# A change to a kernel

A Trainium2 kernel in Tile. Each change is traced through the code before it is run; then its result is given, and at the end why.

## The inputs

From the reference program:

~~~python
kernel_name = 'mk_xattn_ffn_d1_seqx_r4_750c02'
~~~

The reference program's inputs, by name, type and shape:

~~~text
x: float32 [16, 128, 512]
ctx_2048: float32 [16, 128, 512]
L0_xattn_w_in: float32 [384, 128]
L0_xattn_b_in: float32 [384]
L0_xattn_w_out: float32 [128, 128]
L0_xattn_b_out: float32 [128]
L0_xattn_w_ct: float32 [128, 128]
L0_xattn_b_ct: float32 [128]
L0_ffn_Wr: float32 [16, 512]
L0_ffn_bias: float32 [16]
L0_ffn_Wg: float32 [16, 512, 256]
L0_ffn_Wu: float32 [16, 512, 256]
L0_ffn_Wd: float32 [16, 256, 512]
L0_ffn_sWg: float32 [512, 256]
L0_ffn_sWu: float32 [512, 256]
L0_ffn_sWd: float32 [256, 512]
~~~

## The kernel

This version passes the check below.

~~~python
import heapq
import itertools
from contextlib import ExitStack
import concourse.bass as bass
import concourse.tile as tile
from concourse import mybir
from concourse.masks import make_identity
from concourse._compat import with_exitstack
F32 = mybir.dt.float32
F32R = mybir.dt.float32r
BF16 = mybir.dt.bfloat16
I32 = mybir.dt.int32
AF = mybir.ActivationFunctionType
ALU = mybir.AluOpType
AX = mybir.AxisListType
PSUM = bass.MemoryType.PSUM
P = 128
BAND = 64
HEADS = 8
TOPK = 2
MASK = -1e30
LN_EPS = 1e-5
W_EPS = 1e-9
CAPACITY = (512, 448, 416, 384, 352, 320, 320, 288, 272, 256, 256, 256, 224, 208, 192, 160)
@with_exitstack
def xattn_moe_kernel(
    ctx: ExitStack,
    tc: tile.TileContext,
    x: bass.AP,
    enc: bass.AP,
    w_inT: bass.AP,
    b_in: bass.AP,
    w_outT: bass.AP,
    b_out: bass.AP,
    w_ct: bass.AP,
    b_ct: bass.AP,
    wrT: bass.AP,
    r_bias: bass.AP,
    Wg: bass.AP,
    Wu: bass.AP,
    Wd: bass.AP,
    sWg: bass.AP,
    sWu: bass.AP,
    sWd: bass.AP,
    out: bass.AP,
):
    nc = tc.nc
    V = nc.vector
    N, E, T = x.shape
    assert E == P and T == 4 * P
    D = E // HEADS
    B = BAND
    NB = T // B
    NP = HEADS // 2
    SCALE = 1.0 / D**0.5
    NX, H, I = Wg.shape
    HC, IC = H // P, I // P
    GR = 4
    NG = N // GR
    ROWS = N * P
    WX = H + 4
    CAPS = CAPACITY
    NT = [-(-c // P) for c in CAPS]
    NTM = max(NT)
    FAR = float(1 << 20)
    parts = [(0, 0), (0, 1), (0, 2), (1, 0), (1, 1), (2, 0)]
    NS = len(parts) * D
    const = ctx.enter_context(tc.tile_pool(name="const", bufs=1))
    f2 = ctx.enter_context(tc.tile_pool(name="f2", bufs=2))
    yp = ctx.enter_context(tc.tile_pool(name="yp", bufs=3))
    fp = ctx.enter_context(tc.tile_pool(name="fp", bufs=1))
    raws = ctx.enter_context(tc.tile_pool(name="raw", bufs=4))
    wa = ctx.enter_context(tc.tile_pool(name="wa", bufs=1))
    early = ctx.enter_context(ExitStack())
    sk = early.enter_context(tc.tile_pool(name="sk", bufs=1))
    ap = early.enter_context(tc.tile_pool(name="ap", bufs=4))
    xp = early.enter_context(tc.tile_pool(name="xp", bufs=5))
    dr = ctx.enter_context(tc.tile_pool(name="dr", bufs=1, space=bass.MemoryType.DRAM))
    dr2 = ctx.enter_context(tc.tile_pool(name="dr2", bufs=2, space=bass.MemoryType.DRAM))
    xrows = dr.tile([ROWS, WX], F32, tag="xrows", name="xrows")
    def f32(t):
        return t.bitcast(F32)
    acc = {}
    def load_x(n):
        acc[n] = xp.tile([P, T], F32, tag="x", name=f"x{n}")
        nc.sync.dma_start(acc[n], x[n])
    wi = const.tile([P, 3 * E], F32, tag="wi", name="wi")
    wo = const.tile([P, E], F32, tag="wo", name="wo")
    wc = const.tile([P, E], F32, tag="wc", name="wc")
    wr = const.tile([P, HC, NX], F32, tag="wr", name="wr")
    bin_ = const.tile([P, 3], F32, tag="bin", name="bin")
    bo = const.tile([P, 1], F32, tag="bo", name="bo")
    bc = const.tile([P, 1], F32, tag="bc", name="bc")
    rb = const.tile([P, NX], F32, tag="rb", name="rb")
    load_x(0)
    nc.scalar.dma_start(wi, w_inT)
    nc.scalar.dma_start(bin_, b_in.rearrange("(k p) -> p k", p=P))
    nc.scalar.dma_start(wo, w_outT)
    nc.scalar.dma_start(wc, w_ct)
    nc.scalar.dma_start(bo, b_out.rearrange("(p k) -> p k", k=1))
    nc.scalar.dma_start(bc, b_ct.rearrange("(p k) -> p k", k=1))
    nc.scalar.dma_start(wr, wrT.rearrange("(c p) e -> p c e", p=P))
    nc.scalar.dma_start(rb, r_bias.partition_broadcast(P))
    ident = const.tile([P, P], F32, tag="ident", name="ident")
    make_identity(nc, ident)
    identb = const.tile([P, P], BF16, tag="identb", name="identb")
    V.tensor_copy(identb, ident)
    keep = const.tile([P, 2, B], F32, tag="keep", name="keep")
    nc.gpsimd.memset(keep, 1.0)
    for g in range(2):
        rows = slice(B * g, B * (g + 1))
        nc.gpsimd.affine_select(
            out=keep[rows, 0, :], in_=keep[rows, 0, :], compare_op=ALU.is_ge, fill=0.0,
            base=0, pattern=[[1, B]], channel_multiplier=-1,
        )
        nc.gpsimd.affine_select(
            out=keep[rows, 1, :], in_=keep[rows, 1, :], compare_op=ALU.is_ge, fill=0.0,
            base=0, pattern=[[-1, B]], channel_multiplier=1,
        )
    hide = const.tile([P, 2, B], BF16, tag="hide", name="hide")
    V.tensor_scalar(hide, keep, -1.0, -MASK, ALU.add, ALU.mult)
    onesb = const.tile([P, 2 * D], F32, tag="onesb", name="onesb")
    V.memset(onesb, 0.0)
    for g in range(2):
        V.memset(onesb[B * g : B * (g + 1), D * g : D * (g + 1)], 1.0)
    rank = const.tile([P, NX], F32, tag="rank", name="rank")
    iota = const.tile([P, NX], F32, tag="iota", name="iota")
    for k in range(NX):
        nc.gpsimd.memset(rank[:, k : k + 1], float(NX - k))
        nc.gpsimd.memset(iota[:, k : k + 1], float(k))
    mhalf = const.tile([P, N], F32, tag="mhalf", name="mhalf")
    nc.gpsimd.memset(mhalf, -0.5)
    upper = const.tile([P, P], BF16, tag="upper", name="upper")
    nc.gpsimd.memset(upper, 1.0)
    nc.gpsimd.affine_select(
        out=upper, in_=upper, compare_op=ALU.is_gt, fill=0.0,
        base=0, pattern=[[1, P]], channel_multiplier=-1,
    )
    ones = const.tile([P, P], BF16, tag="ones", name="ones")
    nc.gpsimd.memset(ones, 1.0)
    numi = const.tile([P, P], I32, tag="numi", name="numi")
    nc.gpsimd.iota(numi, pattern=[[1, P]], base=0, channel_multiplier=0)
    nums = const.tile([P, P], F32, tag="nums", name="nums")
    V.tensor_copy(nums, numi)
    pidi = const.tile([P, 1], I32, tag="pidi", name="pidi")
    nc.gpsimd.iota(pidi, pattern=[[0, 1]], base=0, channel_multiplier=1)
    pid = const.tile([P, 1], F32, tag="pid", name="pid")
    V.tensor_copy(pid, pidi)
    tok = const.tile([P, N], F32, tag="tok", name="tok")
    tile1 = const.tile([P, TOPK, N], F32, tag="tile1", name="tile1")
    jp = const.tile([P, NTM], F32, tag="jp", name="jp")
    for n in range(N):
        V.tensor_scalar(tok[:, n : n + 1], pid, float(P * n), None, ALU.add)
        nc.gpsimd.memset(tile1[:, :, n : n + 1], float(n + 1))
    for j in range(NTM):
        V.tensor_scalar(jp[:, j : j + 1], pid, float(P * j), None, ALU.add)
    trash = const.tile([P, NTM], F32, tag="trash", name="trash")
    V.tensor_scalar(trash, jp, float(ROWS), None, ALU.add)
    stack = const.tile([2 * NX, NX], F32, tag="stack", name="stack")
    make_identity(nc, stack[0:NX, :])
    nc.sync.dma_start(stack[NX : 2 * NX, :], stack[0:NX, :])
    wr2 = const.tile([P, HC, 2 * NX], F32R, tag="wr2", name="wr2")
    cnt = const.tile([P, NX], F32, tag="cnt", name="cnt")
    hot0 = const.tile([P, NX], F32, tag="hot0", name="hot0")
    e0 = const.tile([P, 1], F32, tag="e0", name="e0")
    e0i = const.tile([P, 1], I32, tag="e0i", name="e0i")
    mv1 = const.tile([P, N, 2], F32, tag="mv1", name="mv1")
    mv2 = const.tile([P, N, 2], F32, tag="mv2", name="mv2")
    rs1 = const.tile([P, N], F32, tag="rs1", name="rs1")
    rs2 = const.tile([P, N], F32, tag="rs2", name="rs2")
    def stats(src, mv, rs, n):
        s6 = f2.tile([P, 6], F32, tag="st", name="st")
        V.bn_stats(s6, src)
        V.bn_aggr(mv[:, n, :], s6)
        yield 0.7
        one = slice(n, n + 1)
        nc.gpsimd.tensor_scalar(rs[:, one], mv[:, n, 1:2], LN_EPS, None, ALU.add)
        nc.gpsimd.tensor_tensor(rs[:, one], rs[:, one], mhalf[:, 0:1], ALU.pow)
    def normalise(dst, src, mv, rs, n):
        V.tensor_scalar(dst, src, mv[:, n, 0:1], rs[:, n : n + 1], ALU.subtract, ALU.mult)
    pool = {}
    WN = HC * I
    def load(k, *mats):
        raw = [raws.tile([P, WN], F32, tag="raw", name=f"raw{k}_{j}") for j in range(3)]
        for t, w in zip(raw, mats):
            nc.sync.dma_start(t.rearrange("p (c i) -> p c i", i=w.shape[-1]), w)
        return raw
    def load_dyn(k, ap):
        v = nc.values_load(
            ap, engines=(mybir.EngineType.SP,), min_val=0, max_val=NX - 1,
            skip_runtime_bounds_check_because="the number of an expert: a sum over a one-hot row",
        )
        return load(
            k, Wg[bass.ds(v, 1)].rearrange("o (c p) i -> p (o c) i", p=P),
            Wu[bass.ds(v, 1)].rearrange("o (c p) i -> p (o c) i", p=P),
            Wd[bass.ds(v, 1)].rearrange("o (c p) h -> p (o c) h", p=P),
        )
    def split_w(pool, k, raw, engines):
        hi = pool.tile([P, 3 * WN], F32R, tag="whi", name=f"whi{k}")
        lo = pool.tile([P, 3 * WN], F32R, tag="wlo", name=f"wlo{k}")
        for j in range(3):
            s = slice(WN * j, WN * (j + 1))
            nc.scalar.copy(hi[:, s], raw[j])
            engines[j].tensor_tensor(lo[:, s], raw[j], f32(hi[:, s]), ALU.subtract)
        return hi, lo
    def views(w):
        return (
            w[:, 0:WN].rearrange("p (c i) -> p c i", c=HC),
            w[:, WN : 2 * WN].rearrange("p (c i) -> p c i", c=HC),
            w[:, 2 * WN :].rearrange("p (c h) -> p c h", c=IC),
        )
    def turn(px, hi, lo, src, m, cols):
        for c in range(HC):
            nc.tensor.transpose(px[:, c, 0:m], src[0:m, P * c : P * (c + 1)], ident[0:m, 0:m])
        yield 0.7
        nc.scalar.copy(hi[:, :, cols], px[:, :, 0:m])
        yield 0.7
        V.tensor_tensor(lo[:, :, cols], px[:, :, 0:m], f32(hi[:, :, cols]), ALU.subtract)
    live = {}
    def weave(*processes):
        queue = [(at, i, p) for i, (at, p) in enumerate(processes)]
        heapq.heapify(queue)
        serial = itertools.count(len(queue))
        while queue:
            at, i, p = heapq.heappop(queue)
            for wait in p:
                if isinstance(wait, (int, float)):
                    heapq.heappush(queue, (at + wait, i, p))
                    break
                heapq.heappush(queue, (at, next(serial), wait))
    def up(name, bank, w, x, n, h, after=None):
        whi, wlo = views(w[0]), views(w[1])
        xhi, xlo = x
        hhi, hlo = h
        for i in range(IC):
            ic = slice(P * i, P * (i + 1))
            ps = []
            for j in range(2):
                ps.append(bank(f"gu{name}_{i}_{j}")[:, 0:n])
                steps = [(a, b, c) for c in range(HC) for a, b in ((whi, xhi), (whi, xlo), (wlo, xhi))]
                for s, (a, b, c) in enumerate(steps):
                    nc.tensor.matmul(
                        ps[j], a[j][:, c, ic], b[:, c, 0:n], start=(s == 0), stop=(s == len(steps) - 1)
                    )
                    if s % 4 == 3:
                        yield 0.9
                if j == 0:
                    ht = pool["x"].tile([P, T], F32, tag="h", name=f"h{name}_{i}")[:, 0:n]
                    silu = nc.scalar.activation(ht, ps[0], AF.Silu)
                    if after is not None:
                        with tc.issue_after(silu.ins):
                            after()
            V.tensor_tensor(ht, ht, ps[1], ALU.mult)
            yield 0.7
            nc.scalar.copy(hhi[:, i, 0:n], ht)
            yield 0.7
            V.tensor_tensor(hlo[:, i, 0:n], ht, f32(hhi[:, i, 0:n]), ALU.subtract)
    def new_h(name):
        return (
            pool["x"].tile([P, IC, T], F32R, tag="hhi", name=f"hhi{name}"),
            pool["x"].tile([P, IC, T], F32R, tag="hlo", name=f"hlo{name}"),
        )
    def down(py, w, h, lo, m):
        whi, wlo = views(w[0])[2], views(w[1])[2]
        hhi, hlo = h
        steps = [(a, b, i) for i in range(IC) for a, b in ((hhi, whi), (hhi, wlo), (hlo, whi))]
        for s, (a, b, i) in enumerate(steps):
            nc.tensor.matmul(
                py[0:m, :], a[:, i, lo : lo + m], b[:, i, :],
                start=(s == 0), stop=(s == len(steps) - 1),
            )
    def clear():
        zero = yp.tile([P, H], F32, tag="y", name="zero")
        nc.gpsimd.memset(zero, 0.0)
        for j in range(NTM):
            nc.sync.dma_start(out[ROWS + P * j : ROWS + P * (j + 1), :], zero)
        yield 1.0
    hot = fp.tile([P, TOPK, N, NX], F32, tag="hot", name="hot")
    place = fp.tile([P, 2, TOPK, N], F32, tag="place", name="place")
    sel = fp.tile([P, N, NX], BF16, tag="sel", name="sel")
    run = fp.tile([P, N + 1, NX], BF16, tag="run", name="run")
    tag4 = fp.tile([P, N, 4], F32, tag="tag4", name="tag4")
    table = fp.tile([P, 2, NX * NTM], F32, tag="table", name="table")
    V.memset(run[:, 0, :], 0.0)
    def over(t, shape, axis):
        if len(t.shape) == 2 and axis == 1:
            t = t.rearrange("p (o e) -> p o e", o=1)
        elif len(t.shape) == 2:
            t = t.rearrange("p (n o) -> p n o", o=1)
        return t.to_broadcast(shape)
    def route(b, bank, xhi, xlo):
        g0 = slice(GR * b, GR * (b + 1))
        S3 = [P, GR, NX]
        pl = bank(f"pl{b}")
        for c in range(HC):
            nc.tensor.matmul(pl[0 : 2 * NX], wr2[:, c, :], xhi[:, c, :], start=(c == 0), stop=False)
            nc.tensor.matmul(
                pl[0 : 2 * NX], wr2[:, c, :], xlo[:, c, :], start=False, stop=(c == HC - 1)
            )
        yield 2.0
        lt = pool["x"].tile([2 * NX, GR * P], F32, tag="lt", name=f"lt{b}")
        nc.scalar.copy(lt, pl[0 : 2 * NX])
        yield 1.0
        pt = bank(f"pt{b}")[:, 0 : GR * NX].rearrange("p (n e) -> p n e", n=GR)
        for i in range(GR):
            nc.tensor.matmul(pt[:, i, :], lt[:, P * i : P * (i + 1)], stack, start=True, stop=True)
        yield 1.0
        def wide(name, dt=F32):
            return f2.tile(S3, dt, tag=name, name=f"{name}{b}")
        def thin(name, dt=F32):
            return f2.tile([P, GR], dt, tag=name, name=f"{name}{b}")
        lg, pb, key, tmp = wide("lg"), wide("pb"), thin("key"), wide("tmp")
        val = [thin("val0"), thin("val1")]
        tot = thin("tot")
        rankb = over(rank, S3, 1)
        V.tensor_tensor(lg, pt, over(rb, S3, 1), ALU.add)
        V.tensor_reduce(tot, lg, AX.X, ALU.max)
        V.tensor_tensor(lg, lg, over(tot, S3, 2), ALU.subtract)
        yield 0.5
        nc.scalar.activation(pb, lg, AF.Exp)
        yield 0.8
        V.tensor_reduce(tot, pb, AX.X, ALU.add)
        V.reciprocal(tot, tot)
        V.tensor_tensor(pb, pb, over(tot, S3, 2), ALU.mult)
        for k in range(TOPK):
            yield 0.4
            V.tensor_reduce(val[k], pb, AX.X, ALU.max)
            V.tensor_tensor(tmp, pb, over(val[k], S3, 2), ALU.is_equal)
            V.tensor_tensor(tmp, tmp, rankb, ALU.mult)
            yield 0.4
            V.tensor_reduce(key, tmp, AX.X, ALU.max)
            V.tensor_tensor(hot[:, k, g0, :], rankb, over(key, S3, 2), ALU.is_equal)
            if k == 0:
                V.tensor_scalar(tag4[:, g0, 1], key, -1.0, float(NX), ALU.mult, ALU.add)
                V.scalar_tensor_tensor(pb, hot[:, 0, g0, :], -2.0, pb, ALU.mult, ALU.add)
        yield 0.4
        V.tensor_tensor(tot, val[0], val[1], ALU.add)
        V.tensor_scalar(tot, tot, W_EPS, None, ALU.add)
        V.reciprocal(tot, tot)
        for k in range(TOPK):
            V.tensor_tensor(tag4[:, g0, 2 + k], val[k], tot, ALU.mult)
        V.tensor_copy(tag4[:, g0, 0], tok[:, g0])
        nc.sync.dma_start(
            xrows[P * GR * b : P * GR * (b + 1), H:].rearrange("(n p) w -> p n w", p=P),
            tag4[:, g0, :],
        )
        yield 0.4
        V.tensor_tensor(sel[:, g0, :], hot[:, 0, g0, :], hot[:, 1, g0, :], ALU.add)
        for n in range(GR * b, GR * (b + 1)):
            nc.gpsimd.tensor_tensor(run[:, n + 1, :], run[:, n, :], sel[:, n, :], ALU.add)
        yield 2.0
        pp = bank(f"pp{b}")[:, 0 : GR * NX].rearrange("p (n e) -> p n e", n=GR)
        nc.tensor.matmul(pp, upper, sel[:, g0, :], start=True, stop=False)
        nc.tensor.matmul(pp, ones, run[:, g0, :], start=False, stop=True)
        yield 0.6
        pos = f2.tile([P, TOPK, GR], F32, tag="pos", name=f"pos{b}")
        posi = f2.tile([P, TOPK, GR], I32, tag="posi", name=f"posi{b}")
        pari = f2.tile([P, 2, TOPK, GR], I32, tag="pari", name=f"pari{b}")
        for k in range(TOPK):
            V.tensor_tensor(tmp, hot[:, k, g0, :], pp, ALU.mult)
            V.tensor_reduce(pos[:, k, :], tmp, AX.X, ALU.add)
        yield 0.4
        V.tensor_copy(posi, pos)
        V.tensor_scalar(pari[:, 0], posi, 7, None, ALU.logical_shift_right)
        V.tensor_scalar(pari[:, 1], posi, P - 1, None, ALU.bitwise_and)
        for j in range(2):
            V.tensor_copy(place[:, j, :, g0], pari[:, j])
        row1 = pool["x"].tile([P, TOPK, GR, P], BF16, tag="row1", name=f"row1_{b}")
        til1 = f2.tile([P, TOPK, GR, NTM], F32, tag="til1", name=f"til1_{b}")
        both = pool["x"].tile([P, TOPK, GR, 2, NX * NTM], BF16, tag="both", name=f"both{b}")
        one = pool["x"].tile([P, GR, NX, NTM], F32, tag="one", name=f"one{b}")
        for k in range(TOPK):
            yield 0.6
            V.tensor_tensor(
                row1[:, k], over(nums, [P, GR, P], 1), over(place[:, 1, k, g0], [P, GR, P], 2),
                ALU.is_equal,
            )
            V.tensor_tensor(
                til1[:, k], over(iota[:, 0:NTM], [P, GR, NTM], 1),
                over(place[:, 0, k, g0], [P, GR, NTM], 2), ALU.is_equal,
            )
            yield 0.6
            V.tensor_tensor(
                one,
                hot[:, k, g0, :].rearrange("p n (e o) -> p n e o", o=1).to_broadcast([P, GR, NX, NTM]),
                til1[:, k].rearrange("p n (o j) -> p n o j", o=1).to_broadcast([P, GR, NX, NTM]),
                ALU.mult,
            )
            yield 0.6
            flat = one.rearrange("p n e j -> p n (e j)")
            V.tensor_tensor(
                both[:, k, :, 0, :], flat, over(tile1[:, k, g0], [P, GR, NX * NTM], 2), ALU.mult
            )
            V.tensor_scalar(both[:, k, :, 1, :], flat, pid, None, ALU.mult)
        yield 1.5
        ptab = bank(f"tab{b}")[:, 0 : 2 * NX * NTM]
        for s in range(TOPK * GR):
            nc.tensor.matmul(
                ptab, row1.rearrange("p k n r -> p (k n) r")[:, s, :],
                both.rearrange("p k n t c -> p (k n) (t c)")[:, s, :],
                start=(s == 0), stop=(s == TOPK * GR - 1),
            )
        yield 1.2
        flat = table.rearrange("p t c -> p (t c)")
        if b == 0:
            V.tensor_copy(flat, ptab)
        else:
            V.tensor_tensor(flat, ptab, flat, ALU.add)
    pool["x"] = early.enter_context(tc.tile_pool(name="ax", bufs=1))
    a1 = early.enter_context(tc.tile_pool(name="a1", bufs=1))
    a2 = early.enter_context(tc.tile_pool(name="a2", bufs=2))
    ps_s = early.enter_context(tc.tile_pool(name="ps_s", bufs=4, space=PSUM))
    ps_o = early.enter_context(tc.tile_pool(name="ps_o", bufs=1, space=PSUM))
    ps_m = early.enter_context(tc.tile_pool(name="ps_m", bufs=2, space=PSUM))
    def exp_ln():
        nc.scalar.preload_act_table_set("natural_log_exp_and_others")
    LATE = 3
    xts = {
        (b, i): dr.tile([P, HC * GR * P], F32, tag=f"xt{-b}_{i}", name=f"xt{-b}_{i}")
        for b in range(-LATE, 0) for i in range(2)
    }
    exp_ln()
    NST = 3
    qst, kst = {}, {}
    for i in (1, 2, 0):
        qst[i] = sk.tile([P, HEADS, T], BF16, tag=f"q{i}", name=f"qst{i}")
        kst[i] = sk.tile([P, HEADS, T], BF16, tag=f"k{i}", name=f"kst{i}")
    vbs = [sk.tile([P, NB, NP, 2 * D], F32, tag=f"v{i}", name=f"vb{i}") for i in range(2)]
    for t in kst.values():
        for i in range(2):
            nc.sync.dma_start(
                t[NS + i : NS + i + 1].rearrange("o h (a c) -> o (h a) c", c=P),
                ones[0 : HEADS * T // P, :],
            )
    for t in vbs:
        for g in range(2):
            nc.gpsimd.memset(t[B * g : B * (g + 1), :, :, D * (1 - g) : D * (2 - g)], 0.0)
    def bank(name):
        return ps_m.tile([P, T], F32, tag="m", name=name)
    V.tensor_copy(wr2[:, :, 0:NX], wr)
    V.tensor_tensor(wr2[:, :, NX:], wr, f32(wr2[:, :, 0:NX]), ALU.subtract)
    bo2 = const.tile([P, 1], F32, tag="bo2", name="bo2")
    won = const.tile([P, E], F32, tag="won", name="won")
    V.tensor_scalar(won, wo, -1.0, None, ALU.mult)
    pb = bank("pb")[:, 0:1]
    nc.tensor.matmul(pb, wo, bin_[:, 2:3], start=True, stop=True)
    V.tensor_tensor(bo2, pb, bo, ALU.add)
    def fetch_x(n):
        load_x(n)
        yield 1.0
    def split_shared():
        raw = load(
            "s", sWg.rearrange("(c p) i -> p c i", p=P), sWu.rearrange("(c p) i -> p c i", p=P),
            sWd.rearrange("(c p) h -> p c h", p=P),
        )
        yield 10.0
        live["sw"] = split_w(wa, "s", raw, (nc.gpsimd,) * 3)
    def project(n):
        xn = a2.tile([P, T], F32, tag="xn", name=f"xn{n}")
        live["xn", n] = xn
        yield from stats(acc[n], mv1, rs1, n)
        yield 1.2 * SLACK
        normalise(xn, acc[n], mv1, rs1, n)
        yield 1.0 * SLACK
        for which in range(2):
            ps = bank(f"p{which}{n}")
            nc.tensor.matmul(ps, wi[:, E * which : E * (which + 1)], xn, start=True, stop=True)
            yield 1.0 * SLACK
            b3 = a1.tile([P, 3, T], BF16, tag=f"b{which}", name=f"b{which}_{n}")
            r = a1.tile([P, T], F32, tag="r", name=f"r{which}_{n}")
            bias = bin_[:, which : which + 1]
            nc.scalar.activation(b3[:, 0], ps, AF.Identity, bias=bias)
            yield 0.8 * SLACK
            V.scalar_tensor_tensor(r, ps, bias, b3[:, 0], ALU.add, ALU.subtract)
            yield 0.9 * SLACK
            nc.scalar.copy(b3[:, 1], r)
            yield 0.8 * SLACK
            V.tensor_tensor(b3[:, 2], r, b3[:, 1], ALU.subtract)
            sp = dr2.tile([3, D, HEADS * T], BF16, tag=f"sp{which}", name=f"sp{which}_{n}")
            nc.sync.dma_start(sp.rearrange("r d (h t) -> (d h) r t", h=HEADS), b3)
            dst = (qst, kst)[which][n % NST].rearrange("p h t -> p (h t)")
            for r, m in ((0, 3), (3, 2), (5, 1)):
                if which == 0:
                    src = sp[(0, 3, 5).index(r)]
                    src = src.rearrange("(o d) f -> o d f", o=1).to_broadcast([m, D, HEADS * T])
                else:
                    src = sp[0:m].rearrange("r d f -> (r d) f")
                nc.sync.dma_start(dst[D * r : D * (r + m)], src)
    def values(n):
        xn = live.pop(("xn", n))
        pv = bank(f"pv{n}").rearrange("p (b c) -> p b c", b=NB)
        wv = wi[:, 2 * E :].rearrange("p (j g d) -> p g j d", g=2, d=D)
        for b in range(NB):
            for g in range(2):
                nc.tensor.matmul(
                    pv[B * g : B * (g + 1), b, :], xn[:, B * b : B * (b + 1)], wv[:, g],
                    start=True, stop=True,
                )
        yield 1.5
        vb = vbs[n % 2]
        for g in range(2):
            rows = slice(B * g, B * (g + 1))
            nc.scalar.copy(
                vb[rows, :, :, D * g : D * (g + 1)],
                pv[rows].rearrange("p b (j d) -> p b j d", d=D),
            )
            yield 0.6
    def window(b):
        return (B if b == 0 else 0), (2 * B if b == NB - 1 else 3 * B)
    def maxima(n):
        mx = a2.tile([P, NP, NB], F32, tag="mx", name=f"mx{n}")
        q, k = qst[n % NST], kst[n % NST]
        for b in range(NB):
            lo, hi = window(b)
            k0 = B * (b - 1)
            for u in range(2):
                ps = ps_s.tile([P, 2, 3 * B], F32, tag="s", name=f"s{n}_{b}_{u}")
                for i in range(2):
                    for g in range(2):
                        h = NP * g + 2 * u + i
                        nc.tensor.matmul(
                            ps[B * g : B * (g + 1), i, lo:hi], q[0:NS, h, B * b : B * (b + 1)],
                            k[0:NS, h, k0 + lo : k0 + hi], start=(i == 0), stop=False,
                            skip_group_check=True,
                        )
                for s in range(2):
                    if (s == 0 and b == 0) or (s == 1 and b == NB - 1):
                        continue
                    nc.tensor.matmul(
                        ps[:, :, 2 * B * s : 2 * B * s + B], identb,
                        hide[:, s : s + 1, :].to_broadcast([P, 2, B]), start=False, stop=True,
                        skip_group_check=True,
                    )
                V.tensor_reduce(mx[:, 2 * u : 2 * u + 2, b], ps[:, :, lo:hi], AX.X, ALU.max)
                yield PACE_M
        yield 0.6
        pm = bank(f"pm{n}")[0 : NB * NP, 0:P]
        nc.tensor.transpose(pm, mx.rearrange("p j b -> p (j b)"), ident)
        yield 0.5
        mb = a2.tile([NB * NP, 2, P], BF16, tag="mb", name=f"mb{n}")
        V.tensor_scalar(mb[:, 0], pm, -1.0, None, ALU.mult)
        V.scalar_tensor_tensor(mb[:, 1], pm, -1.0, mb[:, 0], ALU.mult, ALU.subtract)
        for i in range(2):
            for g in range(2):
                nc.sync.dma_start(
                    q[NS + i : NS + i + 1, NP * g : NP * (g + 1), :].rearrange(
                        "o j (b q) -> o (j b) q", q=B
                    ),
                    mb[:, i, B * g : B * (g + 1)],
                )
    def weigh(n):
        q, k = qst[n % NST], kst[n % NST]
        for b in range(NB):
            lo, hi = window(b)
            q0 = B * (b - 1)
            pt = ap.tile([P, NP, 3 * B], F32, tag="pt", name=f"pt{n}_{b}")
            live["pt", n, b] = pt
            for u in range(2):
                ps = ps_s.tile([P, 2, 3 * B], F32, tag="s", name=f"t{n}_{b}_{u}")
                for i in range(2):
                    for g in range(2):
                        h = NP * g + 2 * u + i
                        nc.tensor.matmul(
                            ps[B * g : B * (g + 1), i, lo:hi],
                            k[0 : NS + 2, h, B * b : B * (b + 1)],
                            q[0 : NS + 2, h, q0 + lo : q0 + hi], start=True, stop=True,
                        )
                nc.scalar.activation(
                    pt[:, 2 * u : 2 * u + 2, lo:hi], ps[:, :, lo:hi], AF.Exp, scale=SCALE
                )
                yield PACE / (2 * NB) if u == 0 else 0
            for s in range(2):
                if (s == 0 and b == 0) or (s == 1 and b == NB - 1):
                    continue
                side = pt[:, :, 2 * B * s : 2 * B * s + B]
                nc.gpsimd.tensor_tensor(
                    side, side, keep[:, s : s + 1, :].to_broadcast([P, NP, B]), ALU.mult
                )
            yield PACE / (2 * NB)
    def attend(n):
        o = ps_o.tile([P, T], F32, tag="o", name=f"o{n}")
        z = ps_o.tile([P, T], F32, tag="z", name=f"z{n}")
        vb = vbs[n % 2]
        for b in range(NB):
            lo, hi = window(b)
            q0 = B * (b - 1)
            pt = live.pop(("pt", n, b))
            for ps, w in ((o, vb[:, b]), (z, None)):
                for j in range(NP):
                    nc.tensor.matmul(
                        ps[2 * D * j : 2 * D * (j + 1), q0 + lo : q0 + hi],
                        onesb if w is None else w[:, j, :], pt[:, j, lo:hi],
                        start=(b == 0), stop=(b == NB - 1), skip_group_check=True,
                    )
                yield PACE / (2 * NB)
        yield 0.8 * SLACK
        rec = a2.tile([P, T], F32, tag="rec", name=f"rec{n}")
        nc.scalar.activation(rec, z, AF.Ln)
        yield 0.6 * SLACK
        nc.scalar.activation(rec, rec, AF.Exp, scale=-1.0)
        ec = a1.tile([P, T], F32, tag="ec", name=f"ec{n}")
        nc.sync.dma_start(ec, enc[n])
        yield 1.0 * SLACK
        y = a2.tile([P, T], F32, tag="yg", name=f"yg{n}")
        V.tensor_tensor(y, z, rec, ALU.mult)
        yield 0.7 * SLACK
        V.tensor_tensor(rec, o, rec, ALU.mult)
        yield 0.7 * SLACK
        V.scalar_tensor_tensor(rec, y, -2.0, rec, ALU.add, ALU.mult)
        yield 1.2 * SLACK
        pz = bank(f"pz{n}")
        nc.tensor.matmul(pz, won, rec, start=True, stop=True)
        yield 1.2 * SLACK
        nc.scalar.activation(y, pz, AF.Relu, bias=bo2)
        yield 0.9 * SLACK
        V.tensor_tensor(y, y, ec, ALU.mult)
        yield 1.2 * SLACK
        pc = bank(f"pc{n}")
        nc.tensor.matmul(pc, wc, y, start=True, stop=True)
        yield 1.2 * SLACK
        V.scalar_tensor_tensor(acc[n], pc, bc, acc[n], ALU.add, ALU.add)
        yield 0.7 * SLACK
        yield from stats(acc[n], mv2, rs2, n)
        yield 1.5 * SLACK
        i, b = n % GR, n // GR
        if i == 0:
            live["xt", b] = (
                pool["x"].tile([P, HC, GR * P], F32R, tag="xhi", name=f"xhi{b}"),
                pool["x"].tile([P, HC, GR * P], F32R, tag="xlo", name=f"xlo{b}"),
            )
        xr = a1.tile([P, H], F32, tag="xr", name=f"xr{n}")
        normalise(xr, acc[n], mv2, rs2, n)
        nc.sync.dma_start(xrows[P * n : P * (n + 1), 0:H], xr)
        nc.sync.dma_start(out[P * n : P * (n + 1), :], acc[n])
        yield 0.8 * SLACK
        px = bank(f"px{n}").rearrange("p (c m) -> p c m", c=HC)
        yield from turn(px, *live["xt", b], xr, P, slice(P * i, P * (i + 1)))
        if i == GR - 1:
            yield 1.0
            yield routes(b)
            if b < NG - LATE:
                yield 4.0
                yield shared(b)
            else:
                for i in range(2):
                    nc.sync.dma_start(xts[b - NG, i], f32(live["xt", b][i]).rearrange("p c t -> p (c t)"))
    def routes(b):
        yield from route(b, bank, *live["xt", b])
        if b == NG - 2:
            pf = bank("pf")[:, 0:NX]
            nc.tensor.matmul(pf, ones, run[:, N - GR, :], start=True, stop=True)
            yield 1.0
            f1, f2_ = (f2.tile([P, NX], F32, tag=t, name=t) for t in ("f1", "f2"))
            V.scalar_tensor_tensor(f1, pf, float(NX), rank, ALU.mult, ALU.add)
            V.tensor_reduce(e0, f1, AX.X, ALU.max)
            V.tensor_scalar(hot0, f1, e0, None, ALU.is_equal)
            V.tensor_tensor(f2_, hot0, iota, ALU.mult)
            V.tensor_reduce(e0, f2_, AX.X, ALU.add)
            V.tensor_copy(e0i, e0)
            yield 2.0
            live["raw0"] = load_dyn(0, e0i[0:1, :])
    def add_shared(n, py):
        ys = yp.tile([P, H], F32, tag="y", name=f"ysb{n}")
        nc.scalar.copy(ys, py)
        nc.gpsimd.dma_start(out[P * n : P * (n + 1), :], ys, accum_op=ALU.add)
    def shared(b):
        h = new_h(f"s{b}")
        yield from up(f"s{b}", bank, live["sw"], live.pop(("xt", b)), GR * P, h, exp_ln)
        yield 1.0
        for m in range(GR):
            n = GR * b + m
            py = bank(f"ys{n}")
            down(py, live["sw"], h, P * m, P)
            yield 1.5
            add_shared(n, py)
    SLACK = 2.0
    PERIOD, PACE, PACE_M = 22.0, 20.0, 0.8
    todo = [(PERIOD, split_shared()), (1.5 * PERIOD, clear())]
    for n in range(N):
        if n:
            todo.append(((n - 2) * PERIOD - 15.0, fetch_x(n)))
        todo.append(((n - 2) * PERIOD, project(n)))
        todo.append(((n - 1) * PERIOD + 9.0, values(n)))
        todo.append(((n - 1) * PERIOD + 1.0, maxima(n)))
        todo.append((n * PERIOD, weigh(n)))
        todo.append((n * PERIOD + 5.0, attend(n)))
    weave(*todo)
    pc = bank("pc")[:, 0:NX]
    nc.tensor.matmul(pc, ones, run[:, N - GR, :], start=True, stop=False)
    for n in range(N - GR, N):
        nc.tensor.matmul(pc, ones, sel[:, n, :], start=False, stop=(n == N - 1))
    V.tensor_copy(cnt, pc)
    early.close()
    reuse = dict(reuse_waits="tile")
    pool["x"] = ctx.enter_context(tc.tile_pool(name="ex", bufs=2, **reuse))
    xg = ctx.enter_context(tc.tile_pool(name="xg", bufs=1, **reuse))
    wb = ctx.enter_context(tc.tile_pool(name="wb", bufs=1, **reuse))
    ep = ctx.enter_context(tc.tile_pool(name="ep", bufs=1, **reuse))
    ps = {}
    def banks(stack, **bufs):
        for tag, n in bufs.items():
            ps[tag] = stack.enter_context(tc.tile_pool(name=f"ps_{tag}{n}", bufs=n, space=PSUM, **reuse))
    first = ctx.enter_context(ExitStack())
    banks(first, x=1, g=3, y=2)
    def bank_g(name):
        return ps["g"].tile([P, T], F32, tag="g", name=name)
    def bank_x(name):
        return ps["x"].tile([P, HC, P], F32, tag="x", name=name)
    def bank_y(name):
        return ps["y"].tile([P, H], F32, tag="y", name=name)
    SQ = [P, NX, NX]
    def ew(name, dt=F32, shape=None):
        return ep.tile(shape or [P, NX], dt, tag=name, name=name)
    ckey, before, order, crank = (ew(k) for k in ("ckey", "before", "order", "crank"))
    orderi = ew("orderi", I32)
    big, hotr = ew("big", shape=SQ), ew("hotr", shape=SQ)
    V.scalar_tensor_tensor(ckey, cnt, float(NX), rank, ALU.mult, ALU.add)
    V.scalar_tensor_tensor(ckey, hot0, FAR, ckey, ALU.mult, ALU.add)
    V.tensor_tensor(big, over(ckey, SQ, 1), over(ckey, SQ, 2), ALU.is_gt)
    V.tensor_reduce(before, big, AX.X, ALU.add)
    V.tensor_tensor(big, over(before, SQ, 1), over(iota, SQ, 2), ALU.is_equal)
    V.tensor_tensor(hotr, big, over(iota, SQ, 1), ALU.mult)
    V.tensor_reduce(order, hotr, AX.X, ALU.add)
    V.tensor_copy(orderi, order)
    S3 = [P, NX, NTM]
    ids, tab = ew("ids", shape=[P, NTM, NX]), ew("tab", shape=S3)
    pick = ew("pick", shape=[P, NX, NTM, NX])
    vm, tr, gi = ew("vm", shape=S3), ew("tr", shape=S3), ew("gi", I32, S3)
    V.scalar_tensor_tensor(
        ids.rearrange("p j e -> p e j"), table[:, 0].rearrange("p (e j) -> p e j", j=NTM), float(P),
        table[:, 1].rearrange("p (e j) -> p e j", j=NTM), ALU.mult, ALU.add,
    )
    def listed(lo, hi):
        n = hi - lo
        r, s3 = slice(lo, hi), [P, n, NTM]
        V.tensor_reduce(tab[:, r], pick[:, r], AX.X, ALU.add)
        V.tensor_tensor(vm[:, r], over(jp, s3, 1), over(crank[:, r], s3, 2), ALU.is_lt)
        V.tensor_scalar(tab[:, r], tab[:, r], -float(P) - FAR, None, ALU.add)
        V.tensor_tensor(tab[:, r], tab[:, r], vm[:, r], ALU.mult)
        V.tensor_scalar(gi[:, r], tab[:, r], FAR, None, ALU.add)
        V.tensor_scalar(tr[:, r], vm[:, r], -1.0, 1.0, ALU.mult, ALU.add)
        V.tensor_tensor(tr[:, r], tr[:, r], over(trash, s3, 1), ALU.mult)
    V.tensor_tensor(hotr[:, 0, :], hot0, cnt, ALU.mult)
    V.tensor_reduce(crank[:, 0:1], hotr[:, 0, :], AX.X, ALU.add)
    V.tensor_tensor(pick[:, 0], ids, over(hot0, [P, NTM, NX], 1), ALU.mult)
    listed(0, 1)
    NBUF = 3
    xgs = [xg.tile([P, NTM, WX], F32, tag=f"xgs{i}", name=f"xgs{i}") for i in range(NBUF)]
    for t in xgs:
        nc.gpsimd.memset(t, 0.0)
    def fetch(dst, index):
        nc.gpsimd.indirect_dma_start(
            out=dst, out_offset=None, in_=xrows,
            in_offset=bass.IndirectOffsetOnAxis(ap=index, axis=0),
            bounds_check=ROWS - 1, oob_is_err=False,
        )
    def rest():
        V.tensor_tensor(hotr, big, over(cnt, SQ, 1), ALU.mult)
        V.tensor_reduce(crank[:, 1:], hotr[:, 1:], AX.X, ALU.add)
        for j in range(NTM):
            V.tensor_tensor(pick[:, 1:, j, :], big[:, 1:], over(ids[:, j, :], [P, NX - 1, NX], 1), ALU.mult)
        listed(1, NX)
    def tile_rows(r):
        cap = GR * P if r < 0 else CAPS[r]
        return [(j, min(P, cap - P * j)) for j in range(-(-cap // P))]
    def gather(r):
        t = xgs[r % NBUF]
        for j, m in tile_rows(r):
            fetch(t[0:m, j, :], gi[0:m, r, j : j + 1])
        return t
    def tags(name, t, nt, er, vmr, trr):
        w = f2.tile([P, NTM], F32, tag="w", name=f"w{name}")
        w2 = f2.tile([P, NTM], F32, tag="w2", name=f"w2{name}")
        ti = f2.tile([P, NTM], I32, tag="ti", name=f"ti{name}")
        s = slice(0, nt)
        V.scalar_tensor_tensor(w[:, s], t[:, s, H + 1], er, t[:, s, H + 2], ALU.is_equal, ALU.mult)
        V.scalar_tensor_tensor(w2[:, s], t[:, s, H + 1], er, t[:, s, H + 3], ALU.not_equal, ALU.mult)
        V.tensor_tensor(w[:, s], w[:, s], w2[:, s], ALU.add)
        V.tensor_tensor(w[:, s], w[:, s], vmr, ALU.mult)
        V.tensor_tensor(w2[:, s], t[:, s, H], vmr, ALU.mult)
        V.tensor_tensor(ti[:, s], w2[:, s], trr, ALU.add)
        return w, ti
    def new_x(name):
        return (
            pool["x"].tile([P, HC, T], F32R, tag="xhi", name=f"xhi{name}"),
            pool["x"].tile([P, HC, T], F32R, tag="xlo", name=f"xlo{name}"),
        )
    def turn_all(r):
        x2 = new_x(f"r{r}")
        if r < 0:
            for i in range(2):
                nc.sync.dma_start(f32(x2[i]).rearrange("p c t -> p (c t)"), xts[r, i])
            return x2
        t = gs[r]
        for j, m in tile_rows(r):
            weave((0.0, turn(bank_x(f"px{r}_{j}"), *x2, t[:, j, :], m, slice(P * j, P * j + m))))
        return x2
    def add_rows(y, index):
        return nc.gpsimd.indirect_dma_start(
            out=out, out_offset=bass.IndirectOffsetOnAxis(ap=index, axis=0),
            in_=y, in_offset=None, compute_op=ALU.add,
        )
    def finish_down(r, w, h, tg):
        for j, m in tile_rows(r):
            py = bank_y(f"y{r}_{j}")
            down(py, w, h, P * j, m)
            if r < 0:
                add_shared(GR * (NG + r) + j, py)
                continue
            wt, ti = tg
            y = yp.tile([P, H], F32, tag="y", name=f"yr{r}_{j}")
            nc.scalar.activation(y[0:m, :], py[0:m, :], AF.Copy, scale=wt[0:m, j : j + 1])
            add = add_rows(y[0:m, :], ti[0:m, j : j + 1])
            if j:
                tc.declare_no_dep(add.ins, group=f"rank{r}", reason="different rows of out")
            tc.add_to_no_dep_group(f"rank{r}", add.ins)
    SPLITTERS = (nc.vector, nc.vector, nc.gpsimd)
    ws, gs, xs2, tg = {}, {}, {}, {}
    def prep(r):
        if r < 0:
            ws[r] = live["sw"]
        else:
            gs[r] = gather(r)
            ws[r] = load_dyn(r, orderi[0:1, r : r + 1]) if r else live["raw0"]
            if r == 0:
                rest()
    def split(r):
        if r >= 0:
            ws[r] = split_w((wb, wa)[r % 2], r, ws[r], SPLITTERS)
    prep(-LATE)
    prep(1 - LATE)
    xs2[-LATE] = turn_all(-LATE)
    prev = None
    for r in range(-LATE, NX):
        if r == 0:
            first.close()
            banks(ctx, x=2, g=4, y=2)
        if r + 2 < NX:
            prep(r + 2)
        if r >= 0:
            tg[r] = tags(r, gs[r], NT[r], order[:, r : r + 1], vm[:, r, 0 : NT[r]], tr[:, r, 0 : NT[r]])
        h = new_h(f"r{r}")
        weave((0.0, up(f"r{r}", bank_g, ws[r], xs2[r], GR * P if r < 0 else CAPS[r], h)))
        if r + 1 < NX:
            xs2[r + 1] = turn_all(r + 1)
        if prev is not None:
            finish_down(*prev)
        if r + 1 < NX:
            split(r + 1)
        prev = (r, ws[r], h, tg.get(r))
    finish_down(*prev)
    NJ = ROWS // P
    S = [P, NX, NJ]
    caps, tile0 = ew("caps"), ew("tile0")
    for r in range(NX):
        nc.gpsimd.memset(caps[:, r : r + 1], float(CAPS[r]))
        nc.gpsimd.memset(tile0[:, r : r + 1], float(CAPS[r] // P))
    nover, obase, otile = ew("nover"), ew("obase"), ew("otile")
    lev, lev2 = ew("lev", shape=S), ew("lev2", shape=S)
    it16 = over(iota[:, 0:NJ], S, 1)
    tile_p = ew("tile_p", shape=[P, NJ])
    V.tensor_scalar(tile_p, iota[:, 0:NJ], float(P), None, ALU.mult)
    V.tensor_tensor(lev, over(tile_p, S, 1), over(crank, S, 2), ALU.is_lt)
    V.tensor_tensor(lev2, it16, over(tile0, S, 2), ALU.is_ge)
    V.tensor_tensor(lev, lev, lev2, ALU.mult)
    V.tensor_reduce(nover, lev, AX.X, ALU.add)
    past = ew("past")
    V.tensor_tensor(past, crank, caps, ALU.is_gt)
    V.tensor_tensor(nover, nover, past, ALU.mult)
    V.tensor_tensor(hotr, over(iota, SQ, 1), over(iota, SQ, 2), ALU.is_lt)
    V.tensor_tensor(hotr, hotr, over(nover, SQ, 1), ALU.mult)
    V.tensor_reduce(obase, hotr, AX.X, ALU.add)
    V.tensor_tensor(otile, tile0, obase, ALU.subtract)
    ntot, ntoti = ew("ntot", shape=[P, 1]), ew("ntoti", I32, [P, 1])
    V.tensor_reduce(ntot, nover, AX.X, ALU.add)
    V.tensor_copy(ntoti, ntot)
    step = ew("step", shape=[P, 1])
    V.memset(step, 0.0)
    total = nc.values_load(
        ntoti[0:1, :], min_val=0, max_val=TOPK * ROWS // P + NX,
        skip_runtime_bounds_check_because="a count of tiles, whose sum the number of tokens bounds",
    )
    def dot(name, a, b):
        o = f2.tile([P, 1], F32, tag=name, name=name)
        m = f2.tile([P, NX], F32, tag=name + "m", name=name + "m")
        V.tensor_tensor(m, a, b, ALU.mult)
        V.tensor_reduce(o, m, AX.X, ALU.add)
        return o
    def col(name, dt=F32):
        return f2.tile([P, 1], dt, tag=name, name=name)
    with tc.For_i(0, total, 1):
        m1 = f2.tile([P, NX], F32, tag="m1", name="m1")
        m2 = f2.tile([P, NX], F32, tag="m2", name="m2")
        V.tensor_scalar(m1, obase, step, None, ALU.is_le)
        V.tensor_tensor(m2, obase, nover, ALU.add)
        V.tensor_scalar(m2, m2, step, None, ALU.is_gt)
        V.tensor_tensor(m1, m1, m2, ALU.mult)
        er, at = dot("er", m1, order), dot("at", m1, otile)
        cap, left = dot("cap", m1, caps), dot("left", m1, crank)
        eri, slot, vo, v2, to = col("eri", I32), col("slot"), col("vo"), col("v2"), col("to")
        V.tensor_copy(eri, er)
        V.tensor_tensor(at, at, step, ALU.add)
        V.scalar_tensor_tensor(slot, at, float(P), pid, ALU.mult, ALU.add)
        V.tensor_tensor(vo, slot, left, ALU.is_lt)
        V.tensor_tensor(v2, slot, cap, ALU.is_ge)
        V.tensor_tensor(vo, vo, v2, ALU.mult)
        V.tensor_scalar(step, step, 1.0, None, ALU.add)
        w = split_w(wb, "o", load_dyn("o", eri[0:1, :]), SPLITTERS)
        V.tensor_scalar(m2, iota, er, None, ALU.is_equal)
        po = bank_y("po")[:, 0:2]
        for k in range(TOPK):
            mine = f2.tile([P, N], F32, tag="mine", name=f"mine{k}")
            here = f2.tile([P, N], F32, tag="here", name=f"here{k}")
            V.tensor_tensor(big, hot[:, k], over(m2, SQ, 1), ALU.mult)
            V.tensor_reduce(mine, big, AX.X, ALU.add)
            V.tensor_scalar(here, place[:, 0, k, :], at, None, ALU.is_equal)
            V.tensor_tensor(mine, mine, here, ALU.mult)
            two = f2.tile([P, N, 2], BF16, tag="two", name=f"two{k}")
            V.tensor_tensor(two[:, :, 0], mine, tile1[:, k], ALU.mult)
            V.tensor_scalar(two[:, :, 1], mine, pid, None, ALU.mult)
            for g in range(NG):
                row1 = pool["x"].tile([P, GR, P], BF16, tag="row1", name=f"rowo{k}_{g}")
                V.tensor_tensor(
                    row1, over(nums, [P, GR, P], 1),
                    over(place[:, 1, k, GR * g : GR * (g + 1)], [P, GR, P], 2), ALU.is_equal,
                )
                for i in range(GR):
                    nc.tensor.matmul(
                        po, row1[:, i, :], two[:, GR * g + i, :],
                        start=(k, g, i) == (0, 0, 0), stop=(k, g, i) == (TOPK - 1, NG - 1, GR - 1),
                    )
        idt = f2.tile([P, 2], F32, tag="idt", name="idt")
        ido, go = col("ido"), col("go", I32)
        V.tensor_copy(idt, po)
        V.scalar_tensor_tensor(ido, idt[:, 0:1], float(P), idt[:, 1:2], ALU.mult, ALU.add)
        V.tensor_scalar(ido, ido, -float(P) - FAR, None, ALU.add)
        V.tensor_tensor(ido, ido, vo, ALU.mult)
        V.tensor_scalar(go, ido, FAR, None, ALU.add)
        V.tensor_scalar(to, vo, -1.0, 1.0, ALU.mult, ALU.add)
        V.tensor_tensor(to, to, trash[:, 0:1], ALU.mult)
        t = xgs[0]
        fetch(t[:, 0, :], go)
        wt, ti = tags("o", t, 1, er, vo, to)
        x2 = new_x("o")
        weave((0.0, turn(bank_x("pxo"), *x2, t[:, 0, :], P, slice(0, P))))
        h = new_h("o")
        weave((0.0, up("o", bank_g, w, x2, P, h)))
        py = bank_y("yo")
        down(py, w, h, 0, P)
        y = yp.tile([P, H], F32, tag="y", name="yo")
        nc.scalar.activation(y, py, AF.Copy, scale=wt[:, 0:1])
        add_rows(y, ti[:, 0:1])
def trash_rows():
    return P * max(*(-(-c // P) for c in CAPACITY))
def kernel(**inputs):
    import numpy as np
    import concourse.bacc as bacc
    from concourse.bass_utils import run_bass_kernel_spmd
    a = {k: np.asarray(v) for k, v in inputs.items()}
    n, e, t = a["x"].shape
    w = a["L0_xattn_w_in"].reshape(3, HEADS // 2, 2, e // HEADS, e)
    b = a["L0_xattn_b_in"].reshape(3, HEADS // 2, 2, e // HEADS)
    w_in = np.concatenate([w[:2].transpose(0, 3, 2, 1, 4).reshape(2 * e, e), w[2].reshape(e, e)])
    b_in = np.concatenate([b[:2].transpose(0, 3, 2, 1).reshape(2 * e), b[2].reshape(e)])
    laid = {
        "x": a["x"],
        "enc": a["ctx_2048"],
        "w_inT": w_in.T,
        "b_in": b_in,
        "w_outT": a["L0_xattn_w_out"].T,
        "b_out": a["L0_xattn_b_out"],
        "w_ct": a["L0_xattn_w_ct"],
        "b_ct": a["L0_xattn_b_ct"],
        "wrT": a["L0_ffn_Wr"].T,
        "r_bias": a["L0_ffn_bias"],
        "Wg": a["L0_ffn_Wg"],
        "Wu": a["L0_ffn_Wu"],
        "Wd": a["L0_ffn_Wd"],
        "sWg": a["L0_ffn_sWg"],
        "sWu": a["L0_ffn_sWu"],
        "sWd": a["L0_ffn_sWd"],
    }
    nc = bacc.Bacc("TRN2", target_bir_lowering=False, num_devices=1)
    arrays, args = {}, []
    for name, v in laid.items():
        v = np.ascontiguousarray(v)
        arrays[f"in_{name}_dram"] = v
        args.append(
            nc.dram_tensor(
                f"in_{name}_dram", v.shape, mybir.dt.from_np(v.dtype), kind="ExternalInput"
            ).ap()
        )
    args.append(nc.dram_tensor("out_0_dram", (n * e + trash_rows(), t), F32, kind="ExternalOutput").ap())
    with tile.TileContext(nc, schedule_with_timeline_sim=True) as tc:
        xattn_moe_kernel(tc, *args)
    r = run_bass_kernel_spmd(nc, [arrays], core_ids=[0])
    return r.results[0]["out_0_dram"][: n * e].reshape(n, e, t)
~~~

## The check

Each version is built for the chip and then run in the instruction-level simulator with its race detector on. The run must end, and the outputs must be finite and agree with the reference within bounds. A version can fail by a data race, a semaphore race, a deadlock, NaN or inf, wrong values, a read of memory that it has not written, or a refusal by the build. The simulator fills memory that was never written with NaN and refuses most reads of bytes that still belong to an earlier tile. Tile gives a tile its slot at its first write; tiles of one tag take their slots in the order in which the code first writes them, while other ready work may be reordered; a deadlock over slots is found when the kernel is built. The race detector takes semaphore waits and drains, with what follows from them, as order. Queue order serves between TensorE's matmuls and transposes, except in the row-tile case below; on another engine it does not order a compute instruction's write after an earlier compute instruction's read, whatever the distance. It also counts as data races, when nothing orders them, two engines on one PSUM bank and 32-partition quadrant, reads included; two matmuls from different row tiles of one tiling mode into one bank and quadrant; and two Pool instructions in which different Q7 cores both read or both write the same 16 partitions, the cores being counted from each operand's start partition. A wait on an engine's compute instruction covers its earlier compute instructions. Most reads of SBUF or PSUM bytes last written under another tensor's name are refused, padding included.

## Change 1, to the kernel above

~~~diff
--- before.py
+++ after.py
@@ -693,8 +693,8 @@
     early.close()
     reuse = dict(reuse_waits="tile")
     pool["x"] = ctx.enter_context(tc.tile_pool(name="ex", bufs=2, **reuse))
+    wb = ctx.enter_context(tc.tile_pool(name="wb", bufs=1, **reuse))
     xg = ctx.enter_context(tc.tile_pool(name="xg", bufs=1, **reuse))
-    wb = ctx.enter_context(tc.tile_pool(name="wb", bufs=1, **reuse))
     ep = ctx.enter_context(tc.tile_pool(name="ep", bufs=1, **reuse))
     ps = {}
     def banks(stack, **bufs):
@@ -735,24 +735,22 @@
         r, s3 = slice(lo, hi), [P, n, NTM]
         V.tensor_reduce(tab[:, r], pick[:, r], AX.X, ALU.add)
         V.tensor_tensor(vm[:, r], over(jp, s3, 1), over(crank[:, r], s3, 2), ALU.is_lt)
-        V.tensor_scalar(tab[:, r], tab[:, r], -float(P) - FAR, None, ALU.add)
-        V.tensor_tensor(tab[:, r], tab[:, r], vm[:, r], ALU.mult)
-        V.tensor_scalar(gi[:, r], tab[:, r], FAR, None, ALU.add)
+        V.scalar_tensor_tensor(gi[:, r], tab[:, r], -float(P), vm[:, r], ALU.add, ALU.mult)
         V.tensor_scalar(tr[:, r], vm[:, r], -1.0, 1.0, ALU.mult, ALU.add)
         V.tensor_tensor(tr[:, r], tr[:, r], over(trash, s3, 1), ALU.mult)
-    V.tensor_tensor(hotr[:, 0, :], hot0, cnt, ALU.mult)
-    V.tensor_reduce(crank[:, 0:1], hotr[:, 0, :], AX.X, ALU.add)
+    cnt0 = ew("cnt0")
+    V.tensor_tensor(cnt0, hot0, cnt, ALU.mult)
+    V.tensor_reduce(crank[:, 0:1], cnt0, AX.X, ALU.add)
     V.tensor_tensor(pick[:, 0], ids, over(hot0, [P, NTM, NX], 1), ALU.mult)
     listed(0, 1)
     NBUF = 3
     xgs = [xg.tile([P, NTM, WX], F32, tag=f"xgs{i}", name=f"xgs{i}") for i in range(NBUF)]
     for t in xgs:
-        nc.gpsimd.memset(t, 0.0)
+        nc.gpsimd.memset(t[:, :, H:], 0.0)
     def fetch(dst, index):
         nc.gpsimd.indirect_dma_start(
             out=dst, out_offset=None, in_=xrows,
             in_offset=bass.IndirectOffsetOnAxis(ap=index, axis=0),
-            bounds_check=ROWS - 1, oob_is_err=False,
         )
     def rest():
         V.tensor_tensor(hotr, big, over(cnt, SQ, 1), ALU.mult)
@@ -933,9 +931,7 @@
         ido, go = col("ido"), col("go", I32)
         V.tensor_copy(idt, po)
         V.scalar_tensor_tensor(ido, idt[:, 0:1], float(P), idt[:, 1:2], ALU.mult, ALU.add)
-        V.tensor_scalar(ido, ido, -float(P) - FAR, None, ALU.add)
-        V.tensor_tensor(ido, ido, vo, ALU.mult)
-        V.tensor_scalar(go, ido, FAR, None, ALU.add)
+        V.scalar_tensor_tensor(go, ido, -float(P), vo, ALU.add, ALU.mult)
         V.tensor_scalar(to, vo, -1.0, 1.0, ALU.mult, ALU.add)
         V.tensor_tensor(to, to, trash[:, 0:1], ALU.mult)
         t = xgs[0]
~~~

### Trace

1. The diff, in order.
 - Pools: `wb` is opened before `xg`, so the SBUF addresses of those two pools move. Counts and tags stay.
 - `listed`: three Vector instructions become one `scalar_tensor_tensor` writing `gi` (I32) from `tab`, `-P`, `vm`.
 - `cnt0`: a new `ep` tag of [P, NX] replaces `hotr[:, 0, :]` as scratch for `crank[:, 0:1]`.
 - `xgs` memset: only columns `H:` (4 of `WX`) are cleared now.
 - `fetch`: `bounds_check` and `oob_is_err` go.
 - Loop: three instructions for `go` become one, from `ido` and `vo`.

2. Pool order. Both pools carry `reuse_waits="tile"` and bufs=1, and both are entered on `ctx`, so they close in reverse order either way. Does a tile of the early pools still have users after this point? `early.close()` follows the whole weave. The late groups' `xhi`/`xlo` were copied to `xts`, and `turn_all` reads them back from there. `live["sw"]` sits in `wa` and `live["raw0"]` in `raws`, both older pools on `ctx`. Everything that a new `wb` or `xg` tile can wait on was traced earlier and needs nothing traced later, so no cycle forms. The swap closes as an address change.

3. `gi` before and after. `ids` is table0*128 + table1, where a filled slot holds `tile1` = n+1 and the partition p. For token n=0, p=5: ids = 133, and (133-128)*1 = 5. For n=15, p=127: 2048+127-128 = 2047. So a valid slot gives the row, as the old form did: (133-128-FAR)+FAR = 5. For an empty slot, ids = 0 and vm = 0: (0-128)*0 = -0.0, which becomes integer 0, where it used to be FAR.
 The new index is therefore always a real row of `xrows`, provided vm = 1 implies a filled slot. vm is `jp < crank`, with crank the expert's count. Positions run without gaps from the `upper` and `run` matmuls, and `til1` records tiles 0 to 3, so each slot below min(count, 512) is filled. No negative or large index arises.

4. Operand legality. `scalar_tensor_tensor(gi, tab, -float(P), vm, ADD, MULT)` has the argument form of the existing `f1` instruction. Both tensors are fp32 in SBUF starting at partition 0, so the different-quadrant case that the Trainium skill warns of for two SBUF inputs does not arise. The output is I32 with shape [P, n, NTM] like its inputs. Compute is fp32 and the values stay below 2^24, so the integers are exact. `tab` is no longer rewritten; does anyone else read it? The only readers are in `listed`. Closed.

5. `cnt0`. `ew("cnt0")` allocates under its own tag; `V.tensor_tensor(cnt0, hot0, cnt, ALU.mult)` writes it all, then the reduce reads it. `hot0` was written in `routes(NG-2)` and `cnt` after the weave. `hotr` loses one write; its next use is `rest()`, whose `V.tensor_tensor(hotr, big, ...)` writes it whole before `hotr[:, 1:]` is read. Growth is 64 bytes a partition before padding; that needs no sum.

6. The memset. Which bytes of `xgs` are now unwritten? Columns 0..H-1 until the gather lands. Previously an out-of-bounds slot left its row as it was, at the memset zeros or at an older rank's row; now every slot among the m gathered rows has an in-range index, so every row 0..m-1 is written whole, all 516 columns.
 First trip, r=0: CAPS 512, four tiles with m=128, all rows written. Middle, r=7: CAPS 288, tiles m = 128, 128, 32; buffer 7%3 = 1. Last, r=15: CAPS 160, tiles m = 128, 32; buffer 0.

7. Who reads past m? `turn` transposes `src[0:m, ...]`, so its reads match the gather's rows exactly. `tags` reads `t[:, s, H]` to `t[:, s, H+3]` over all 128 partitions for nt tiles. For r=1, CAPS 448, tile 3 has m=64: rows 64..127 of columns H: come from the narrow memset `t[:, :, H:]`, which covers all partitions and all NTM tiles. So they are zeros, or older tags later, and finite. `wt` and `ti` on those rows are not used, since `finish_down` slices `[0:m]`. Nothing reads columns 0..H-1 beyond m.

8. Is the gather ordered after the memset and the earlier owner of the slot? `fetch` writes `t[0:m, j, :]`, which overlaps the memset on columns H:, so Tile traces a write-after-write edge. The memset is the tile's first write and gives it its slot. Whether `reuse_waits="tile"` puts the earlier tenant's waits on that write for the whole tile or per region is builder code not printed. By name it is per tile, and a per-region form would give the DMA its own waits. No printed line shows a gap.

9. Values on empty slots. Row 0 of `xrows` is read: columns 0..H-1 from `attend(0)`, tags from `route(0)`, both traced before any gather, and finite. The FFN result is finite. `tags` multiplies w by `vmr` = 0, so `y` is py*0 = 0. `ti` = tag*0 + `tr`, where tr = (1-0)*(ROWS+128j+p): a distinct trash row per slot, within the NTM*128 extra rows, so the uniqueness that the DMA page asks of accumulate indices holds. Row 0 is not added to. Repeated source indices are harmless; the uniqueness rule is for destinations.

10. `fetch` without a bounds check. `add_rows` already calls `indirect_dma_start` with no `bounds_check`, so the argument is optional in the printed code. Indices 0..2047 fit `xrows`, given the ranges in step 3.

11. The loop. For an extra tile `at`=3 of an expert with cap 416 and count 430: slots 384..511; vo is 1 for 416..429. Slot 390 has a real `ido` but vo = 0: (row)*0 = 0, fetch row 0, weight 0, trash row. Slot 420 gives its row. Slot 500 gives -128*0 = 0. All 128 rows of `t[:, 0, :]` are written before `turn`. `go` is I32, written by the one new instruction and read by the DMA under the same tile; `FAR` is still defined for `ckey`.

12. Weighing. The removal of the bounds check, the zero index and the narrow memset depend on each other, and all hold together. The riskiest new access is the read of columns 0..H-1 in `turn` without a prior clear; it is closed by `fetch(t[0:m, j, :], gi[0:m, r, j : j + 1])` with the same m and an index that is always in range. What remains uncertain is only the reuse behaviour behind the narrow first write. The forecast is a pass.

Verdict before the run: it passes the check (chance of passing: 88 in 100).

### Result

The version passed the check.

## Why change 1 passed

A near version read memory that it had not written, or went out of bounds:

~~~text
RuntimeError: Attempt to read data for sbuf tensor xgs1_7349 (id: 512) accessed memory that's partially uninitialized
~~~

From that version to this one:

~~~diff
--- before.py
+++ after.py
@@ -746,4 +746,6 @@
     NBUF = 3
     xgs = [xg.tile([P, NTM, WX], F32, tag=f"xgs{i}", name=f"xgs{i}") for i in range(NBUF)]
+    for t in xgs:
+        nc.gpsimd.memset(t[:, :, H:], 0.0)
     def fetch(dst, index):
         nc.gpsimd.indirect_dma_start(
~~~

Two different sets of bytes of `xgs` needed the old full memset.

Columns 0..H-1 are read only by `turn`, through `src[0:m, ...]`. `fetch(t[0:m, j, :], gi[0:m, r, j : j + 1])` writes exactly those rows. An empty slot's index is now (0-128)*0 = 0, a real row, so no gathered row is left unwritten, and `FAR` or the bounds check is not needed to skip it.

Columns H.. are read more widely. `tags` takes `t[:, s, H]` to `t[:, s, H + 3]` on all 128 partitions. For r = 1, CAPS is 448, so tile 3 gathers 448-384 = 64 rows, and partitions 64..127 of its tag columns come only from `nc.gpsimd.memset(t[:, :, H:], 0.0)`.

The near version lacks that memset, and the run stops on `xgs1`, called "partially uninitialized". Rank 0 uses `xgs0` with 512 rows, so it is filled whole; rank 1 is the first to leave a gap. The message names the tensor but no instruction; the reader is likely the first `scalar_tensor_tensor` in `tags`. The rule, that a read of unwritten memory is refused, is the checker's, shown by the message; the extents come from the code.

On a chip. No chip run of this version is shown, and a pass in the simulator leaves that open.

The trace in hindsight. The forecast was right. Step 7 decided it: it set the 128-partition reads of `tags` against the 64 rows gathered for r = 1 and named the narrow memset as their only first writer, in the very buffer the near version's message names. Step 6's capacities, row counts and buffer numbers recount correctly. Step 8 left the meaning of `reuse_waits="tile"` to unprinted builder code; the pass settles, for the simulator, that the narrower first write into reused memory raised no complaint, and likewise that `fetch` builds without `bounds_check`, which step 10 inferred from `add_rows`.

To carry over. When a memset is narrowed because a gather now fills every row it names, compare the partitions and columns of each reader with the gather's `0:m`, taking a rank whose last tile is partial; a reader over all partitions still needs its columns written beyond row m, by a clear or by an earlier gather into the same tile.
